# A change to a kernel

A Trainium2 kernel in Tile for eight cores. Each change is traced through the code before it is run; then its result is given, and at the end why.

## The inputs

The reference program's inputs, by name, type and shape, before any split over the cores:

~~~text
x: bfloat16 [128, 128, 512]
adj: bfloat16 [128, 128, 128]
L0_gnn_W: bfloat16 [8, 512, 64]
L0_gnn_b: bfloat16 [8, 64]
L0_gnn_a_self: bfloat16 [8, 64]
L0_gnn_a_neigh: bfloat16 [8, 64]
L1_gnn_W1: bfloat16 [1024, 512]
L1_gnn_b1: bfloat16 [1024]
L1_gnn_gamma: bfloat16 [1024]
L1_gnn_beta: bfloat16 [1024]
L1_gnn_W2: bfloat16 [512, 1024]
L1_gnn_b2: bfloat16 [512]
~~~

## The kernel

This version passes the check below.

~~~python
from concourse import mybir
import concourse.bass as bass
from concourse.libnrt import PhysicalAddress, get_dma_mask_from_physical, logical_to_physical_core_id
BF = mybir.dt.bfloat16
F32 = mybir.dt.float32
A = mybir.AluOpType
ACT = mybir.ActivationFunctionType
ET = mybir.EngineType
NB = 16
G = 2
NG = NB // G
SAFE = 50.0
RG = [list(range(8))]
def input_shard_spec():
    ax = ("core_a", "core_b", "hbm")
    return {"x": (ax, None, None), "adj": (ax, None, None)}
def kernel(tc, ins, outs):
    nc = tc.nc
    x, adj = ins["x"], ins["adj"]
    W, b0 = ins["L0_gnn_W"], ins["L0_gnn_b"]
    a_s, a_n = ins["L0_gnn_a_self"], ins["L0_gnn_a_neigh"]
    W1, b1 = ins["L1_gnn_W1"], ins["L1_gnn_b1"]
    gam, bet = ins["L1_gnn_gamma"], ins["L1_gnn_beta"]
    W2, b2 = ins["L1_gnn_W2"], ins["L1_gnn_b2"]
    out = outs[0]
    V, S, P_, T, SP = nc.vector, nc.scalar, nc.gpsimd, nc.tensor, nc.sync
    def bc(ap, shape):
        return ap.to_broadcast(shape)
    with (
        tc.tile_pool(name="const", bufs=1) as cp,
        tc.tile_pool(name="work", bufs=2) as wp,
        tc.tile_pool(name="ppz", bufs=2, space=bass.MemoryType.PSUM) as ppz,
        tc.tile_pool(name="pmm", bufs=2, space=bass.MemoryType.PSUM) as pmm,
        tc.tile_pool(name="slow", bufs=1) as sp,
        tc.tile_pool(name="pacc", bufs=1, space=bass.MemoryType.PSUM) as pacc,
        tc.tile_pool(name="php", bufs=2, space=bass.MemoryType.PSUM) as php,
        tc.tile_pool(name="dram", bufs=1, space=bass.MemoryType.DRAM) as dp,
    ):
        every = {ET.PE, ET.SP, ET.DVE, ET.Activation, ET.Pool}
        order = tc.manual_schedule(engines=every)
        order.__enter__()
        wz = cp.tile([128, 256], BF, name="wz")
        def keep_warm(n):
            pt = pacc.tile([128, 2, 512], F32, name="acc")
            for _ in range(n):
                T.matmul(pt[:, 0, 0:256], lhsT=wz[:, 0:128], rhs=wz[:], start=True, stop=True)
        ident = cp.tile([128, 128], BF, name="ident")
        identf = cp.tile([128, 128], F32, name="identf")
        V.memset(identf[:], 0.0)
        V.memset(wz[:], 0.5)
        keep_warm(9)
        P_.affine_select(out=identf[:], in_=identf[:], compare_op=A.not_equal, fill=1.0, base=0,
                         pattern=[[-1, 128]], channel_multiplier=1)
        V.tensor_copy(out=ident[:], in_=identf[:])
        ones1 = cp.tile([128, 1], BF, name="ones1")
        V.memset(ones1[:], 1.0)
        epsc = cp.tile([128, 1], F32, name="epsc")
        V.memset(epsc[:], 1e-5)
        mhalf = cp.tile([128, 1], F32, name="mhalf")
        V.memset(mhalf[:], -0.5)
        warm = cp.tile([128, 1], F32, name="warm")
        S.activation(out=warm[:], in_=epsc[:], func=ACT.Exp)
        Ab = cp.tile([128, 8, 2, 2], BF, name="Ab")
        V.memset(Ab[:], 0.0)
        w1 = cp.tile([128, NB, 2], BF, name="w1")
        V.memset(w1[:], 1.0)
        hTs = []
        for i in range(2):
            h_ = cp.tile([128, 8, G, 130], BF, name=f"hT{i}")
            V.memset(h_[:, :, :, 128:130], 1.0)
            hTs.append(h_)
        xs = [cp.tile([128, G, 512], BF, name=f"x{g}") for g in range(NG)]
        Wsb = cp.tile([128, 8, 4, 64], BF, name="Wsb")
        W1n = cp.tile([128, 8, 512], BF, name="W1n")
        W2n = cp.tile([128, 4, 1024], BF, name="W2n")
        b0B = cp.tile([128, 512], BF, name="b0B")
        b2B = cp.tile([128, 512], BF, name="b2B")
        An = cp.tile([128, NB, 128], BF, name="An")
        avec = cp.tile([16, 2, 64], BF, name="avec")
        cvec = cp.tile([24, 128], BF, name="cvec")
        wrow = cp.tile([NB, 128], BF, name="wrow")
        xv = x.rearrange("(g n) c d -> g c n d", n=G)
        adv = adj.rearrange("n c e -> c n e")
        W1v = W1.rearrange("(a p) d -> p a d", p=128)
        SP.dma_start(xs[0][:], xv[0])
        SP.dma_start(avec[0:8, :, :], bc(a_s[:, :].unsqueeze(1), [8, 2, 64]))
        SP.dma_start(avec[8:16, :, :], bc(a_n[:, :].unsqueeze(1), [8, 2, 64]))
        P_.dma_start(wrow[:], adj[:, 0, :])
        P_.dma_start(cvec[0:8, :], b1.rearrange("(k p) -> k p", p=128))
        P_.dma_start(cvec[8:16, :], gam.rearrange("(k p) -> k p", p=128))
        P_.dma_start(cvec[16:24, :], bet.rearrange("(k p) -> k p", p=128))
        SP.dma_start(Wsb[:].rearrange("p h k u -> p h (k u)"), W.rearrange("h (p k) u -> p h (k u)", k=4))
        SP.dma_start(An[:, 0:4, :], adv[:, 0:4, :])
        SP.dma_start(b0B[:], b0.rearrange("h u -> (h u)").partition_broadcast(128))
        SP.dma_start(xs[1][:], xv[1])
        SP.dma_start(W1n[:, 0:4, :], W1v[:, 0:4, :])
        SP.dma_start(W1n[:, 4:8, :], W1v[:, 4:8, :])
        SP.dma_start(xs[2][:], xv[2])
        SP.dma_start(xs[3][:], xv[3])
        SP.dma_start(W2n[:], W2.rearrange("(a p) h -> p a h", p=128))
        SP.dma_start(xs[4][:], xv[4])
        gsc = cp.tile([128, 8, 2], BF, name="gsc")
        rows = cp.tile([2, 512], BF, name="rows")
        sel = cp.tile([2, 2, 128], BF, name="sel")
        V.tensor_copy(out=sel[:], in_=bc(ident[0:2, 0:2].unsqueeze(2), [2, 2, 128]))
        xTs = [cp.tile([128, 4, G, 128], BF, name=f"xT{g}") for g in range(NG)]
        def xpose(g, act=False):
            for n in range(G):
                pt = ppz.tile([128, 4, 128], BF, name="pz") if n else pmm.tile([128, 4, 128], BF, name="mm")
                xk = xs[g][:, n, :].rearrange("p (f k) -> p k f", k=4)
                for k in range(4):
                    T.transpose(pt[:, k, :], xk[:, k, :], ident[:])
                if n == 0 or act:
                    S.copy(out=xTs[g][:, :, n, :], in_=pt[:])
                else:
                    V.tensor_copy(out=xTs[g][:, :, n, :], in_=pt[:])
        Wa = cp.tile([128, 4, 16], BF, name="Wa")
        WT = cp.tile([128, 4, 4, 128], BF, name="WT")
        ccol = cp.tile([128, 24], F32, name="ccol")
        def wa_part():
            pa_ = php.tile([128, 16], BF, name="hp")
            T.transpose(pa_[:], avec[:].rearrange("p a u -> p (a u)"), ident[0:16, 0:16])
            for k2 in range(2):
                rows = slice(64 * k2, 64 * k2 + 64)
                V.tensor_copy(out=Ab[rows, :, k2, :], in_=pa_[rows, :].rearrange("p (t h) -> p h t", t=2))
            for c in range(4):
                pt = ppz.tile([128, 4, 128], BF, name="pz") if c > 1 else pmm.tile([128, 4, 128], BF, name="mm")
                for m in range(4):
                    h, kp = 2 * c + m // 2, m % 2
                    T.transpose(pt[:, m, :], Wsb[:, h, 2 * kp:2 * kp + 2, :].rearrange("p k u -> p (k u)"), ident[:])
                if c % 2:
                    S.copy(out=WT[:, c], in_=pt[:])
                else:
                    V.tensor_copy(out=WT[:, c], in_=pt[:])
        def wa_sum():
            pw = php.tile([128, 8, 2, 4], F32, name="hp")
            for h in range(8):
                for kp in range(2):
                    T.matmul(pw[:, h, kp, :], lhsT=WT[:, h // 2, 2 * (h % 2) + kp, :],
                             rhs=Ab[:, h].rearrange("p k t -> p (k t)"), start=True, stop=True)
            for t in range(2):
                V.tensor_copy(out=Wa[:, :, 8 * t:8 * t + 8],
                              in_=pw[:].rearrange("p h kp (k t) -> p (kp k) h t", t=2)[:, :, :, t])
        sc = cp.tile([128, NB, 16], F32, name="sc")
        E8 = cp.tile([128, NB, 8, 2], BF, name="E8")
        E2 = cp.tile([128, NB, 8], BF, name="E2")
        Fb = [cp.tile([128, 4, 8, 128], BF, name=f"F{q}") for q in range(4)]
        def scores(b0_, nb):
            ps = php.tile([128, nb, 16], F32, name="hp")
            for j in range(nb):
                g, n = (b0_ + j) // G, (b0_ + j) % G
                for k in range(4):
                    T.matmul(ps[:, j, :], lhsT=xTs[g][:, k, n, :], rhs=Wa[:, k, :], start=k == 0, stop=k == 3)
            scs = cp.tile([128, nb, 8], F32, name=f"scs{b0_}")
            V.tensor_copy(out=scs[:], in_=ps[:, :, 0:8])
            V.tensor_copy(out=sc[:, b0_:b0_ + nb, :], in_=ps[:])
            return scs
        def factors(b0_, nb, scs):
            ns = slice(b0_, b0_ + nb)
            pst = php.tile([8 * nb, 128], F32, name="hp")
            T.transpose(pst[:], scs[:].rearrange("p a b -> p (a b)"), identf[:])
            Fr = cp.tile([8 * nb, 128], BF, name=f"Fr{b0_}")
            S.activation(out=Fr[:], in_=pst[:], func=ACT.Exp, scale=-0.8)
            S.activation(out=E8[:, ns], in_=bc(sc[:, ns, 8:16].unsqueeze(3), [128, nb, 8, 2]), func=ACT.Exp, scale=0.8)
            S.activation(out=E2[:, ns, :], in_=sc[:, ns, 8:16], func=ACT.Exp, scale=0.2)
            return Fr
        fds = {}
        def rows_out(b0_, nb, Fr):
            fds[b0_] = fd = dp.tile([8 * nb, 128], BF, name=f"fd{b0_}")
            SP.dma_start(fd[:], Fr[:])
        def rows_in(b0_, nb):
            fd = fds[b0_]
            for a in range(0, nb, 2):
                j = (b0_ + a) % 4
                SP.dma_start(Fb[b0_ // 4][:, j:j + 2].rearrange("p a h i -> p (a h i)"),
                             fd[8 * a:8 * a + 16, :].rearrange("a i -> (a i)").partition_broadcast(128))
        def rows_dma(b0_, nb, Fr):
            rows_out(b0_, nb, Fr)
            rows_in(b0_, nb)
        def rows_pe(b0_, Fr):
            for a in range(2):
                for hh in range(2):
                    pf = ppz.tile([128, 4, 128], F32, name="pz") if a else pmm.tile([128, 4, 128], F32, name="mm")
                    for m in range(4):
                        r = 8 * a + 4 * hh + m
                        T.matmul(pf[:, m, :], lhsT=bc(ident[0:16, r:r + 1], [16, 128]), rhs=Fr[:], start=True, stop=True)
                    (S.copy if hh else V.tensor_copy)(out=Fb[b0_ // 4][:, (b0_ + a) % 4, 4 * hh:4 * hh + 4, :], in_=pf[:])
        def flag_a(b0_, nb):
            mx = cp.tile([128, 1], F32, name=f"mx{b0_}")
            V.tensor_reduce(out=mx[:], in_=sc[:, b0_:b0_ + nb, :], axis=mybir.AxisListType.XY, op=A.max,
                            apply_absolute_value=True)
            return mx
        def flag_b(b0_, mx):
            pm = php.tile([1, 128], F32, name="hp")
            T.transpose(pm[:], mx[:], identf[:])
            mr = cp.tile([1, 1], F32, name=f"mr{b0_}")
            V.tensor_reduce(out=mr[:], in_=pm[:], axis=mybir.AxisListType.X, op=A.max)
            fl = cp.tile([1, 1], mybir.dt.int32, name=f"fl{b0_}")
            V.tensor_scalar(out=fl[:], in0=mr[:], scalar1=SAFE, scalar2=None, op0=A.is_le)
            return fl
        H = cp.tile([128, NB, 128], BF, name="H")
        HT = cp.tile([128, NB, 128], BF, name="HT")
        GT = cp.tile([128, NB, 128], BF, name="GT")
        Be = cp.tile([128, NB], F32, name="Be")
        G1 = cp.tile([128, NB], F32, name="G1")
        def guarded_recip(dst, src):
            msk = wp.tile([128, 4, 2], F32, name="msk")
            V.tensor_scalar(out=msk[:], in0=src, scalar1=0.0, scalar2=None, op0=A.is_gt)
            V.tensor_scalar(out=dst, in0=src, scalar1=1e-30, scalar2=None, op0=A.max)
            V.reciprocal(out=dst, in_=dst)
            V.tensor_tensor(out=dst, in0=dst, in1=msk[:], op=A.mult)
        def edge_w():
            pc = php.tile([128, NB], BF, name="hp")
            T.transpose(pc[:], wrow[:], ident[0:NB, 0:NB])
            V.tensor_copy(out=w1[:, :, 0], in_=pc[:])
        def small_cols():
            pc = php.tile([128, 24], BF, name="hp")
            T.transpose(pc[:], cvec[:], ident[0:24, 0:24])
            V.tensor_copy(out=ccol[:], in_=pc[:])
            V.tensor_scalar(out=gsc[:, :, 0], in0=ccol[:, 16:24], scalar1=0.5, scalar2=None, op0=A.mult)
            V.tensor_scalar(out=gsc[:, :, 1], in0=ccol[:, 8:16], scalar1=-1.0 / 1024, scalar2=None, op0=A.mult)
        def adj_h(q):
            ns = slice(4 * q, 4 * q + 4)
            V.tensor_scalar(out=H[:, ns, :], in0=An[:, ns, :], scalar1=0.0, scalar2=None, op0=A.not_equal)
        def adj_ht(q):
            ns = slice(4 * q, 4 * q + 4)
            p1 = pmm.tile([128, 4, 128], F32, name="mm")
            for j in range(4):
                T.matmul(p1[:, j, :], lhsT=H[:, 4 * q + j, :], rhs=ident[:], start=True, stop=True)
            S.copy(out=HT[:, ns, :], in_=p1[:])
        dgs, Us = {}, {}
        def adj_deg(q):
            ns = slice(4 * q, 4 * q + 4)
            pd = php.tile([128, 4, 4], F32, name="hp")
            for j in range(4):
                T.matmul(pd[:, j, 2:3], lhsT=H[:, 4 * q + j, :], rhs=ones1[:], start=True, stop=True)
                T.matmul(pd[:, j, 0:2], lhsT=HT[:, 4 * q + j, :], rhs=w1[:, 4 * q + j, :], start=True, stop=True)
            dd = wp.tile([128, 4, 2], F32, name="dd")
            guarded_recip(dd[:], pd[:, :, 0:3:2])
            V.tensor_copy(out=Be[:, ns], in_=dd[:, :, 1])
            V.tensor_tensor(out=G1[:, ns], in0=dd[:, :, 0], in1=pd[:, :, 1], op=A.mult)
            dg = wp.tile([128, 4, 128], BF, name="dg", bufs=2)
            for j in range(4):
                V.tensor_scalar(out=dg[:, j, :], in0=ident[:], scalar1=dd[:, j, 0:1], scalar2=None, op0=A.mult)
            dgs[q] = dg
        def adj_u_pe(q):
            dg = dgs.pop(q)
            Us[q] = p2 = ppz.tile([128, 4, 128], F32, name="pz")
            for j in range(4):
                T.matmul(p2[:, j, :], lhsT=H[:, 4 * q + j, :], rhs=dg[:, j, :], start=True, stop=True)
        def adj_u_out(q):
            ns = slice(4 * q, 4 * q + 4)
            p2 = Us.pop(q)
            U = wp.tile([128, 4, 128], BF, name="U", bufs=2)
            V.tensor_tensor(out=U[:], in0=p2[:], in1=bc(Be[:, ns].unsqueeze(2), [128, 4, 128]), op=A.mult)
            Us[q] = U
        def adj_u(q):
            adj_u_pe(q)
            adj_u_out(q)
        def adj_g(q):
            ns = slice(4 * q, 4 * q + 4)
            U = Us.pop(q)
            p3 = ppz.tile([128, 4, 128], F32, name="pz")
            for j in range(4):
                T.matmul(p3[:, j, :], lhsT=HT[:, 4 * q + j, :], rhs=U[:, j, :], start=True, stop=True)
            S.copy(out=GT[:, ns, :], in_=p3[:])
        W1T = cp.tile([128, 4, 1024], BF, name="W1T")
        W2T = cp.tile([128, 8, 512], BF, name="W2T")
        vB = cp.tile([128, 2, 512], BF, name="vB")
        def w1_t(hb):
            pt = php.tile([128, 4, 128], BF, name="hp") if hb % 2 else ppz.tile([128, 4, 128], BF, name="pz")
            for k in range(4):
                T.transpose(pt[:, k, :], W1n[:, hb, k * 128:(k + 1) * 128], ident[:])
            S.copy(out=W1T[:, :, hb * 128:(hb + 1) * 128], in_=pt[:])
        def w2_t(hb):
            pt = php.tile([128, 4, 128], BF, name="hp") if hb % 2 else ppz.tile([128, 4, 128], BF, name="pz")
            for o4 in range(4):
                T.transpose(pt[:, o4, :], W2n[:, o4, hb * 128:(hb + 1) * 128], ident[:])
            V.tensor_copy(out=W2T[:, hb, :], in_=pt[:].rearrange("p a b -> p (a b)"))
        def w1s(*hbs):
            for hb in hbs:
                w1_t(hb)
        def w2s(*hbs):
            for hb in hbs:
                w2_t(hb)
        def w2_rows():
            pr = php.tile([2, 512], F32, name="hp")
            for hb in range(8):
                T.matmul(pr[:], lhsT=gsc[:, hb, :], rhs=W2T[:, hb, :], start=hb == 0, stop=hb == 7)
            S.copy(out=rows[:], in_=pr[:])
        def w2_spread(t):
            pv = php.tile([128, 512], F32, name="hp")
            T.matmul(pv[:], lhsT=sel[:, t, :], rhs=rows[:], start=True, stop=True)
            S.copy(out=vB[:, t, :], in_=pv[:])
        def w2_centre(*hbs):
            for hb in hbs:
                if hb > 4:
                    S.activation(out=W2T[:, hb, :], in_=W2T[:, hb, :], func=ACT.Identity, scale=ccol[:, 8 + hb:9 + hb])
                    P_.tensor_tensor(out=W2T[:, hb, :], in0=W2T[:, hb, :], in1=vB[:, 1, :], op=A.add)
                else:
                    V.scalar_tensor_tensor(out=W2T[:, hb, :], in0=W2T[:, hb, :], scalar=ccol[:, 8 + hb:9 + hb],
                                           in1=vB[:, 1, :], op0=A.mult, op1=A.add)
        sT = dp.tile([NB, 16, 128], F32, name="sT")
        mT = dp.tile([NB, 8, 128], F32, name="mT")
        def guard(fl, b0_, nb, last):
            rv = nc.values_load(fl[0:1, 0:1], engines=[ET.DVE, ET.Activation, ET.SP], min_val=0, max_val=1)
            with tc.If(rv < 1):
                for b in range(b0_, b0_ + nb):
                    SP.dma_start(sT[b].rearrange("k j -> j k"), sc[:, b, :])
                    nBt = sp.tile([128, 8, 128], F32, name="sl0")
                    SP.dma_start(nBt[:].rearrange("p h j -> p (h j)"),
                                 sT[b, 8:16].rearrange("h j -> (h j)").partition_broadcast(128))
                    big = sp.tile([128, 128], F32, name="big")
                    V.tensor_scalar(out=big[:], in0=An[:, b, :], scalar1=0.0, scalar2=-1e30, op0=A.is_equal, op1=A.mult)
                    V.tensor_tensor(out=nBt[:], in0=nBt[:], in1=bc(big[:].unsqueeze(1), [128, 8, 128]), op=A.add)
                    m8 = sp.tile([128, 8], F32, name="m8")
                    V.tensor_reduce(out=m8[:], in_=nBt[:], axis=mybir.AxisListType.X, op=A.max)
                    V.tensor_tensor(out=m8[:], in0=m8[:], in1=sc[:, b, 0:8], op=A.add)
                    V.scalar_tensor_tensor(out=m8[:], in0=m8[:], scalar=0.2, in1=m8[:], op0=A.mult, op1=A.max)
                    SP.dma_start(mT[b].rearrange("h i -> i h"), m8[:])
                    sB = sp.tile([128, 8, 128], F32, name="sl0")
                    SP.dma_start(sB[:].rearrange("p h i -> p (h i)"),
                                 sT[b, 0:8].rearrange("h i -> (h i)").partition_broadcast(128))
                    mB = sp.tile([128, 8, 128], F32, name="sl1")
                    SP.dma_start(mB[:].rearrange("p h i -> p (h i)"), mT[b].rearrange("h i -> (h i)").partition_broadcast(128))
                    V.tensor_tensor(out=sB[:], in0=sB[:], in1=bc(sc[:, b, 8:16].unsqueeze(2), [128, 8, 128]), op=A.add)
                    V.scalar_tensor_tensor(out=sB[:], in0=sB[:], scalar=0.2, in1=sB[:], op0=A.mult, op1=A.max)
                    V.tensor_tensor(out=sB[:], in0=sB[:], in1=mB[:], op=A.subtract)
                    V.tensor_scalar(out=sB[:], in0=sB[:], scalar1=0.0, scalar2=None, op0=A.min)
                    S.activation(out=Fb[b // 4][:, b % 4], in_=sB[:], func=ACT.Exp)
                V.memset(E8[:, b0_:b0_ + nb], 0.0)
                V.memset(E2[:, b0_:b0_ + nb], 1.0)
                if last:
                    S.activation(out=warm[:], in_=epsc[:], func=ACT.Sqrt)
        stages = [dp.tile([8, 128 * 512], BF, name=f"stage{b}") for b in range(NB)]
        D = {}
        def tl(key, b, shape, dt=BF, bufs=2):
            D[key, b] = wp.tile(shape, dt, name=key, bufs=bufs)
            return D[key, b]
        def feats(b):
            g, n = b // G, b % G
            D["pf", b] = pf = pmm.tile([128, 512], F32, name="mm")
            for k in range(4):
                T.matmul(pf[:], lhsT=xTs[g][:, k, n, :], rhs=Wsb[:, :, k, :], start=k == 0, stop=k == 3)
            fr = tl("fr", b, [128, 8, 64])
            S.copy(out=fr[:], in_=pf[:].rearrange("p (h u) -> p h u", u=64))
        def bias(b):
            fb = tl("fb", b, [128, 512])
            P_.tensor_tensor(out=fb[:], in0=D["fr", b][:].rearrange("p h u -> p (h u)"), in1=b0B[:], op=A.add)
        def fe(b):
            if ("fb", b) not in D:
                bias(b)
            fb = D["fb", b]
            fe = tl("fe", b, [128, 8, 66], bufs=3)
            P_.tensor_copy(out=fe[:, :, 64], in_=E2[:, b, :])
            P_.tensor_tensor(out=fe[:, :, 0:64], in0=fb[:].rearrange("p (h u) -> p h u", u=64),
                             in1=bc(E2[:, b, :].unsqueeze(2), [128, 8, 64]), op=A.mult)
        def probs(b):
            Pm = tl("Pm", b, [128, 8, 128])
            V.tensor_tensor(out=Pm[:].rearrange("p h (i t) -> p h i t", t=2),
                            in0=Fb[b // 4][:, b % 4].rearrange("p h (i t) -> p h i t", t=2),
                            in1=bc(E8[:, b].unsqueeze(2), [128, 8, 64, 2]), op=A.max)
        def mask_probs(b):
            Pm = D["Pm", b]
            Pq = tl("Pq", b, [128, 8, 128])
            V.tensor_tensor(out=Pq[:], in0=Pm[:], in1=bc(HT[:, b, :].unsqueeze(1), [128, 8, 128]), op=A.mult)
        def attend(b):
            fe, Pq = D["fe", b], D["Pq", b]
            D["acc", b] = acc = pacc.tile([128, 2, 512], F32, name="acc")
            for h in range(8):
                T.matmul(acc[:, h // 4, (h % 4) * 65:(h % 4) * 65 + 65], lhsT=Pq[:, h, :], rhs=fe[:, h, 0:65], start=True, stop=True)
        def stats(key, b, z):
            V.bn_stats(out=tl(key + "s", b, [128, 6], F32)[:], in_=z)
        def aggr(key, b):
            V.bn_aggr(out=tl(key + "m", b, [128, 2], F32)[:], in_=D[key + "s", b][:])
        def root(key, b, var):
            r = tl(key + "r", b, [128, 1], F32)
            if key == "a" and b < 4:
                P_.tensor_scalar(out=r[:], in0=var, scalar1=1e-5, scalar2=None, op0=A.add)
                P_.tensor_tensor(out=r[:], in0=r[:], in1=mhalf[:], op=A.pow)
            else:
                S.activation(out=r[:], in_=var, func=ACT.Sqrt, bias=epsc[:])
        def rstd(key, b):
            r = D[key + "r", b]
            if key == "a" and b < 4:
                return r[:]
            V.reciprocal(out=r[:], in_=r[:])
            return r[:]
        def acc_out(b):
            rl = tl("rl", b, [128, 2, 256])
            S.activation(out=rl[:].rearrange("p a (h u) -> p a h u", u=64),
                         in_=D["acc", b][:, :, 0:260].rearrange("p a (h u) -> p a h u", u=65)[:, :, :, 0:64], func=ACT.Relu)
        def ln1_r(b):
            r = tl("r", b, [128, 2, 4, 2])
            with nc.allow_low_precision(reason="one rounding of the softmax scale, as fine as the bf16 rows it scales"):
                V.reciprocal(out=r[:], in_=bc(D["acc", b][:, :, 64:260:65].unsqueeze(3), [128, 2, 4, 2]))
        def ln1_t(b):
            V.tensor_tensor(out=tl("t", b, [128, 512])[:].rearrange("p (h i t) -> p h i t", h=8, t=2),
                            in0=D["rl", b][:].rearrange("p a (h i t) -> p (a h) i t", h=4, t=2),
                            in1=bc(D["r", b][:].rearrange("p a h t -> p (a h) t").unsqueeze(2), [128, 8, 32, 2]), op=A.mult)
        def ln1_z(b):
            V.tensor_tensor(out=tl("z1", b, [128, 512])[:], in0=D["t", b][:], in1=xs[b // G][:, b % G, :], op=A.add)
        def ln1_s(b):
            stats("a", b, D["z1", b][:])
        def ln1_g(b):
            aggr("a", b)
        def ln1_b(b):
            root("a", b, D["am", b][:, 1:2])
        def ln1_c(b):
            V.tensor_scalar(out=tl("y", b, [128, 512], bufs=5)[:], in0=D["z1", b][:], scalar1=D["am", b][:, 0:1],
                            scalar2=rstd("a", b), op0=A.subtract, op1=A.mult)
        def resid(b):
            rn, rn2 = tl("rn", b, [128, 512]), tl("rn2", b, [128, 512])
            S.activation(out=rn[:], in_=vB[:, 0, :], func=ACT.Identity, scale=G1[:, b:b + 1])
            P_.tensor_tensor(out=rn2[:], in0=rn[:], in1=b2B[:], op=A.add)
            P_.tensor_tensor(out=tl("yb", b, [128, 512], bufs=3)[:], in0=D["y", b][:], in1=rn2[:], op=A.add)
        def spread(b):
            g, n = b // G, b % G
            if n == 0:
                tl("GyT", g, [128, 4, G, 128])
            D["pg", b] = pg = php.tile([128, 4, 128], F32, name="hp")
            for k in range(4):
                T.matmul(pg[:, k, :], lhsT=D["y", b][:, k * 128:(k + 1) * 128], rhs=GT[:, b, :], start=True, stop=True)
        def spread_out(b):
            S.copy(out=D["GyT", b // G][:, :, b % G, :], in_=D["pg", b][:])
        def hidden(g, *hbs):
            hT, gy = hTs[g % 2], D["GyT", g]
            for hb in hbs:
                ph = php.tile([128, G * 128], F32, name="hp")
                for k in range(4):
                    T.matmul(ph[:], lhsT=W1T[:, k, hb * 128:(hb + 1) * 128], rhs=gy[:, k].rearrange("p n c -> p (n c)"),
                             start=k == 0, stop=k == 3)
                S.activation(out=hT[:, hb, :, 0:128], in_=ph[:].rearrange("p (n c) -> p n c", c=128), func=ACT.Relu,
                             bias=ccol[:, hb:hb + 1])
        def second_a(b):
            hT, n = hTs[b // G % 2], b % G
            D["pz", b] = pz = ppz.tile([128, 512], F32, name="pz")
            D["gr", b] = gr = php.tile([128, 129], F32, name="hp")
            for hb in range(4):
                T.matmul(pz[:], lhsT=hT[:, hb, n, 0:128], rhs=W2T[:, hb, :], start=hb == 0, stop=False)
            for hb in range(8):
                T.matmul(gr[:], lhsT=hT[:, hb, n, 0:128], rhs=hT[:, hb, n, 0:129], start=hb == 0, stop=hb == 7)
        def second_b(b):
            hT, n = hTs[b // G % 2], b % G
            for hb in range(4, 8):
                T.matmul(D["pz", b][:], lhsT=hT[:, hb, n, 0:128], rhs=W2T[:, hb, :], start=False, stop=hb == 7)
        def inner_s(b):
            tl("ss", b, [128, 4], F32)
            V.scalar_tensor_tensor(out=tl("junk", b, [128, 128])[:], in0=D["gr", b][:, 0:128], scalar=1.0 / 1024, in1=ident[:],
                                   op0=A.mult, op1=A.mult, accum_out=D["ss", b][:, 0:1])
            V.tensor_scalar(out=D["ss", b][:, 1:2], in0=D["gr", b][:, 128:129], scalar1=1.0 / 1024, scalar2=None, op0=A.mult)
        def inner_v(b):
            ss = D["ss", b]
            V.scalar_tensor_tensor(out=ss[:, 2:3], in0=ss[:, 1:2], scalar=ss[:, 1:2], in1=ss[:, 0:1], op0=A.mult, op1=A.subtract)
        def inner_m(b):
            ss = D["ss", b]
            V.tensor_scalar(out=ss[:, 2:3], in0=ss[:, 2:3], scalar1=-1.0, scalar2=0.0, op0=A.mult, op1=A.max)
        def inner_b(b):
            root("h", b, D["ss", b][:, 2:3])
        def inner_c(b):
            rstd("h", b)
        def scale_z(b):
            S.activation(out=tl("z", b, [128, 512])[:], in_=D["pz", b][:], func=ACT.Identity, scale=D["hr", b][:])
        def finish(b):
            D["pq", b] = pq = pmm.tile([128, 512], F32, name="mm")
            T.matmul(pq[:], lhsT=GT[:, b, :], rhs=D["z", b][:], start=True, stop=True)
        def ln2_q(b):
            q = tl("q", b, [128, 512])
            V.scalar_tensor_tensor(out=q[:], in0=D["yb", b][:], scalar=2.0, in1=D["pq", b][:], op0=A.mult, op1=A.add)
        def ln2_s(b):
            stats("q", b, D["q", b][:])
        def ln2_g(b):
            aggr("q", b)
        def ln2_b(b):
            root("q", b, D["qm", b][:, 1:2])
        def ln2_c(b):
            g, n = b // G, b % G
            if n == 0:
                tl("ot", g, [128, G, 512], bufs=3)
            V.tensor_scalar(out=D["ot", g][:, n, :], in0=D["q", b][:], scalar1=D["qm", b][:, 0:1], scalar2=rstd("q", b),
                            op0=A.subtract, op1=A.mult)
        ob = out.rearrange("(r b) c d -> r b c d", b=NB)
        def send(b):
            o = D["ot", b // G][:, b % G, :]
            for arm in tc.SwitchCoreId([ET.Pool, ET.SP], n=128):
                me = arm.logical % 8
                root = logical_to_physical_core_id(arm.logical - me, arm.node_id_4, trn_type="TRN2")
                if me == 0:
                    if b == 0:
                        cc.wait_entry_barrier(synchronizes=[s[:] for s in stages])
                    SP.dma_start(ob[0, b], o)
                    inc = 0
                    for r in range(1, 8):
                        src = logical_to_physical_core_id(arm.logical + r, arm.node_id_4, trn_type="TRN2")
                        inc += bin(get_dma_mask_from_physical(src, root)).count("1")
                    cc.wait_inc(cc.sems[b], inc, acquire=[stages[b][:]])
                    SP.dma_start(ob[1:8, b].rearrange("r c d -> r (c d)"), stages[b][1:8])
                else:
                    pa = PhysicalAddress.from_phys(root, node_id=arm.node_id_4)
                    cc.remote_dma(stages[b][me].rearrange("(c d) -> c d", c=128), o,
                                  remote_sem=cc.sems[b], pid=pa.pnc, routing_id=pa.rid,
                                  dma_engine_mask=get_dma_mask_from_physical(arm.pa.phys, root))
        def do(*steps):
            for f, b in steps:
                if 0 <= b < NB:
                    f(b)
        def hid(g, *hbs):
            if 0 <= g < NG:
                hidden(g, *hbs)
        def half_b2():
            V.tensor_scalar(out=b2B[:], in0=b2B[:], scalar1=0.5, scalar2=None, op0=A.mult)
        late = {}
        def flag2():
            late["mx"] = flag_a(4, 12)
        fill = {
            (0, 4): lambda: (adj_deg(1),),
            (0, 5): lambda: (adj_u(1), adj_h(2)),
            (1, 0): lambda: adj_g(1),
            (1, 2): lambda: adj_ht(2),
            (1, 5): lambda: adj_deg(2),
            (2, 1): lambda: (adj_u(2), adj_h(3)),
            (2, 3): lambda: adj_g(2),
            (3, 2): lambda: adj_ht(3),
            (3, 5): lambda: adj_deg(3),
            (4, 1): lambda: adj_u(3),
            (4, 3): lambda: adj_g(3),
        }
        def before():
            xpose(0)
            keep_warm(4)
            wa_part()
            edge_w()
            adj_h(0)
            adj_ht(0)
            wa_sum()
            adj_deg(0)
            do((feats, 0), (bias, 0))
            s0 = scores(0, 2)
            xpose(1)
            F0 = factors(0, 2, s0)
            s2 = scores(2, 2)
            mx = flag_a(0, 4)
            keep_warm(3)
            rows_pe(0, F0)
            fl = flag_b(0, mx)
            late["F2"] = factors(2, 2, s2)
            adj_u_pe(0)
            return fl
        def start():
            do((probs, 0), (mask_probs, 0), (fe, 0))
            adj_u_out(0)
            w1s(0)
            do((feats, 1), (bias, 1), (fe, 1))
            rows_out(2, 2, late["F2"])
            SP.dma_start(xs[5][:], xv[5])
            SP.dma_start(xs[6][:], xv[6])
            rows_in(2, 2)
            SP.dma_start(xs[7][:], xv[7])
            SP.dma_start(An[:, 4:16, :], adv[:, 4:16, :])
            SP.dma_start(b2B[:], b2[:].partition_broadcast(128))
            w1s(1)
            keep_warm(4)
            do((attend, 0), (acc_out, 0), (ln1_r, 0), (probs, 1), (mask_probs, 1))
            w1s(2, 3)
            adj_g(0)
            do((ln1_t, 0), (ln1_z, 0), (ln1_s, 0), (ln1_g, 0), (ln1_b, 0))
            w1s(4)
            do((attend, 1), (acc_out, 1), (ln1_r, 1))
            w1s(5)
            do((ln1_t, 1), (ln1_z, 1), (ln1_c, 0), (ln1_s, 1), (ln1_g, 1), (ln1_b, 1))
            w1s(6, 7)
            small_cols()
            xpose(2, True)
            keep_warm(8)
            do((spread, 0), (spread_out, 0), (feats, 2), (fe, 2))
            w2s(0, 1)
            keep_warm(4)
            do((ln1_c, 1), (spread, 1), (spread_out, 1), (probs, 2), (mask_probs, 2))
        def first():
            w2s(2, 3)
            hid(0, 0, 1)
            xpose(3, True)
            hid(0, 2, 3)
            do((attend, 2), (acc_out, 2), (probs, 3), (mask_probs, 3), (ln1_r, 2), (feats, 3), (fe, 3))
            w2s(4, 5)
            hid(0, 4, 5)
            w2s(6, 7)
            do((ln1_t, 2), (ln1_z, 2), (ln1_s, 2), (ln1_g, 2), (ln1_b, 2))
            hid(0, 6, 7)
            w2_rows()
            s4 = scores(4, 4)
            do((attend, 3), (acc_out, 3), (ln1_r, 3), (ln1_c, 2))
            w2_spread(1)
            xpose(4, True)
            w2_centre(0, 5, 1)
            do((ln1_t, 3), (ln1_z, 3), (ln1_s, 3), (ln1_g, 3), (ln1_b, 3))
            rows_dma(4, 4, factors(4, 4, s4))
            w2_centre(6, 2, 3)
            xpose(5, True)
            do((second_a, 0))
            s8 = scores(8, 4)
            xpose(6, True)
            w2_centre(7, 4)
            do((inner_s, 0), (inner_v, 0), (inner_m, 0), (ln1_c, 3))
            rows_dma(8, 4, factors(8, 4, s8))
            xpose(7)
            do((second_b, 0))
            s12 = scores(12, 4)
            mx = flag_a(4, 12)
            rows_dma(12, 4, factors(12, 4, s12))
            late["fl"] = flag_b(4, mx)
            do((inner_b, 0))
            w2_spread(0)
            half_b2()
            adj_h(1)
            adj_ht(1)
            do((resid, 0))
        def group(g):
            def slot(i):
                fill.get((g, i), lambda: None)()
            a, b = g * G, g * G + 1
            a1, b1, a2, b2, a0, b0_ = a + 2, b + 2, a + 4, b + 4, a - 2, b - 2
            last = g >= NG - 1
            if g:
                do((fe, b1))
            slot(0)
            hid(g, 0, 1)
            slot(6)
            do((attend, a1), (acc_out, a1), (ln1_r, a1))
            if g < NG:
                do((ln2_b, a0), (ln2_c, a0), (send, a0))
            do((ln1_t, a1), (ln1_z, a1))
            slot(1)
            hid(g, 2, 3)
            do((finish, b0_), (ln2_q, b0_), (ln1_s, a1), (ln2_s, b0_), (ln1_g, a1), (ln2_g, b0_))
            hid(g, 4, 5)
            if last:
                do((ln2_b, b0_), (ln2_c, b0_), (send, b0_))
            slot(2)
            do((attend, b1), (acc_out, b1))
            hid(g, 6, 7)
            do((ln1_b, a1), (ln1_r, b1), (ln1_c, a1), (ln1_t, b1), (ln1_z, b1))
            if not last:
                do((ln2_b, b0_))
            do((resid, a))
            slot(3)
            do((second_a, a), (inner_s, a), (ln1_s, b1), (inner_v, a), (ln1_g, b1))
            if not last:
                do((ln2_c, b0_), (send, b0_))
            do((inner_m, a), (ln1_b, b1), (inner_b, a), (second_b, a))
        def group_b(g):
            def slot(i):
                fill.get((g, i), lambda: None)()
            a, b = g * G, g * G + 1
            a1, b1, a2, b2, a0, b0_ = a + 2, b + 2, a + 4, b + 4, a - 2, b - 2
            last = g >= NG - 1
            slot(4)
            do((spread, a1), (spread_out, a1), (feats, a2), (probs, a2), (ln1_c, b1), (inner_c, a), (scale_z, a))
            do((fe, a2), (mask_probs, a2))
            do((second_a, b), (inner_s, b))
            if last:
                do((inner_v, b), (inner_m, b), (inner_b, b), (finish, a), (ln2_q, a), (ln2_s, a), (second_b, b), (resid, b), (inner_c, b), (scale_z, b),
                   (ln2_g, a), (ln2_b, a), (ln2_c, a), (send, a))
                return
            do((spread, b1), (spread_out, b1), (inner_v, b), (resid, b), (second_b, b), (inner_m, b),
               (inner_b, b), (probs, b2), (inner_c, b), (mask_probs, b2), (scale_z, b))
            slot(5)
            do((finish, a), (ln2_q, a), (ln2_s, a), (ln2_g, a), (feats, b2))
        fl0 = before()
        order.__exit__(None, None, None)
        guard(fl0, 0, 4, False)
        with tc.manual_schedule(engines=every):
            start()
            first()
        guard(late["fl"], 4, 12, True)
        with tc.collective(replica_groups=RG, shared_outs=[s[:] for s in stages], sems=NB) as cc:
            with tc.manual_schedule(engines=every):
                group_b(0)
                for g in range(1, NG + 1):
                    group(g)
                    group_b(g)
~~~

## The check

Each version is built for the chip and then run in the instruction-level simulator with its race detector on. The run must end, and the outputs must be finite and agree with the reference within bounds. A version can fail by a data race, a semaphore race, a deadlock, NaN or inf, wrong values, a read of memory that it has not written, or a refusal by the build. The simulator fills memory that was never written with NaN and refuses most reads of bytes that still belong to an earlier tile. Tile gives a tile its slot at its first write; tiles of one tag take their slots in the order in which the code first writes them, while other ready work may be reordered; a deadlock over slots is found when the kernel is built.

## Change 1, to the kernel above

~~~diff
--- before.py
+++ after.py
@@ -292,17 +292,15 @@
             pv = php.tile([128, 512], F32, name="hp")
             T.matmul(pv[:], lhsT=sel[:, t, :], rhs=rows[:], start=True, stop=True)
             S.copy(out=vB[:, t, :], in_=pv[:])
-        def w2_centre(*hbs):
+        def w2_scale():
+            for hb in range(8):
+                V.tensor_scalar(out=W2T[:, hb, :], in0=W2T[:, hb, :], scalar1=ccol[:, 8 + hb:9 + hb], scalar2=None, op0=A.mult)
+        def w2_centre(e, *hbs):
             for hb in hbs:
-                if hb > 4:
-                    S.activation(out=W2T[:, hb, :], in_=W2T[:, hb, :], func=ACT.Identity, scale=ccol[:, 8 + hb:9 + hb])
-                    P_.tensor_tensor(out=W2T[:, hb, :], in0=W2T[:, hb, :], in1=vB[:, 1, :], op=A.add)
-                else:
-                    V.scalar_tensor_tensor(out=W2T[:, hb, :], in0=W2T[:, hb, :], scalar=ccol[:, 8 + hb:9 + hb],
-                                           in1=vB[:, 1, :], op0=A.mult, op1=A.add)
+                e.tensor_tensor(out=W2T[:, hb, :], in0=W2T[:, hb, :], in1=vB[:, 1, :], op=A.add)
         sT = dp.tile([NB, 16, 128], F32, name="sT")
         mT = dp.tile([NB, 8, 128], F32, name="mT")
-        def guard(fl, b0_, nb, last):
+        def guard(fl, b0_, nb):
             rv = nc.values_load(fl[0:1, 0:1], engines=[ET.DVE, ET.Activation, ET.SP], min_val=0, max_val=1)
             with tc.If(rv < 1):
                 for b in range(b0_, b0_ + nb):
@@ -330,8 +328,7 @@
                     S.activation(out=Fb[b // 4][:, b % 4], in_=sB[:], func=ACT.Exp)
                 V.memset(E8[:, b0_:b0_ + nb], 0.0)
                 V.memset(E2[:, b0_:b0_ + nb], 1.0)
-                if last:
-                    S.activation(out=warm[:], in_=epsc[:], func=ACT.Sqrt)
+        late = {"exp": True}
         stages = [dp.tile([8, 128 * 512], BF, name=f"stage{b}") for b in range(NB)]
         D = {}
         def tl(key, b, shape, dt=BF, bufs=2):
@@ -375,14 +372,15 @@
             V.bn_aggr(out=tl(key + "m", b, [128, 2], F32)[:], in_=D[key + "s", b][:])
         def root(key, b, var):
             r = tl(key + "r", b, [128, 1], F32)
-            if key == "a" and b < 4:
+            if late.get("exp"):
+                late["pool", key, b] = True
                 P_.tensor_scalar(out=r[:], in0=var, scalar1=1e-5, scalar2=None, op0=A.add)
                 P_.tensor_tensor(out=r[:], in0=r[:], in1=mhalf[:], op=A.pow)
             else:
                 S.activation(out=r[:], in_=var, func=ACT.Sqrt, bias=epsc[:])
         def rstd(key, b):
             r = D[key + "r", b]
-            if key == "a" and b < 4:
+            if ("pool", key, b) in late:
                 return r[:]
             V.reciprocal(out=r[:], in_=r[:])
             return r[:]
@@ -459,6 +457,11 @@
             root("h", b, D["ss", b][:, 2:3])
         def inner_c(b):
             rstd("h", b)
+        def centre_z(b):
+            V.tensor_copy(out=tl("hs", b, [128, 1], F32)[:], in_=D["gr", b][:, 128:129])
+            zc = tl("zc", b, [128, 512], F32)
+            V.scalar_tensor_tensor(out=zc[:], in0=vB[:, 1, :], scalar=D["hs", b][:], in1=D["pz", b][:], op0=A.mult, op1=A.add)
+            D["pz", b] = zc
         def scale_z(b):
             S.activation(out=tl("z", b, [128, 512])[:], in_=D["pz", b][:], func=ACT.Identity, scale=D["hr", b][:])
         def finish(b):
@@ -509,14 +512,13 @@
                 hidden(g, *hbs)
         def half_b2():
             V.tensor_scalar(out=b2B[:], in0=b2B[:], scalar1=0.5, scalar2=None, op0=A.mult)
-        late = {}
         def flag2():
             late["mx"] = flag_a(4, 12)
         fill = {
-            (0, 4): lambda: (adj_deg(1),),
-            (0, 5): lambda: (adj_u(1), adj_h(2)),
-            (1, 0): lambda: adj_g(1),
-            (1, 2): lambda: adj_ht(2),
+            (1, 0): lambda: adj_deg(1),
+            (1, 1): lambda: adj_u(1),
+            (1, 3): lambda: (adj_g(1), adj_h(2)),
+            (1, 4): lambda: adj_ht(2),
             (1, 5): lambda: adj_deg(2),
             (2, 1): lambda: (adj_u(2), adj_h(3)),
             (2, 3): lambda: adj_g(2),
@@ -579,49 +581,58 @@
         def first():
             w2s(2, 3)
             hid(0, 0, 1)
-            xpose(3, True)
+            xpose(3)
+            do((probs, 3), (mask_probs, 3))
             hid(0, 2, 3)
-            do((attend, 2), (acc_out, 2), (probs, 3), (mask_probs, 3), (ln1_r, 2), (feats, 3), (fe, 3))
+            do((attend, 2), (acc_out, 2), (ln1_r, 2), (feats, 3), (fe, 3))
             w2s(4, 5)
             hid(0, 4, 5)
+            do((ln1_t, 2), (ln1_z, 2))
             w2s(6, 7)
-            do((ln1_t, 2), (ln1_z, 2), (ln1_s, 2), (ln1_g, 2), (ln1_b, 2))
+            xpose(4)
+            do((ln1_s, 2), (ln1_g, 2), (ln1_b, 2))
             hid(0, 6, 7)
+            s4 = scores(4, 4)
+            do((attend, 3), (acc_out, 3), (ln1_r, 3))
             w2_rows()
-            s4 = scores(4, 4)
-            do((attend, 3), (acc_out, 3), (ln1_r, 3), (ln1_c, 2))
-            w2_spread(1)
-            xpose(4, True)
-            w2_centre(0, 5, 1)
-            do((ln1_t, 3), (ln1_z, 3), (ln1_s, 3), (ln1_g, 3), (ln1_b, 3))
+            xpose(5, True)
+            w2_scale()
+            do((ln1_c, 2), (ln1_t, 3), (ln1_z, 3), (ln1_s, 3), (ln1_g, 3), (ln1_b, 3))
             rows_dma(4, 4, factors(4, 4, s4))
-            w2_centre(6, 2, 3)
-            xpose(5, True)
             do((second_a, 0))
             s8 = scores(8, 4)
+            w2_spread(1)
+            do((inner_s, 0), (inner_v, 0), (inner_m, 0), (inner_b, 0), (second_b, 0))
             xpose(6, True)
-            w2_centre(7, 4)
-            do((inner_s, 0), (inner_v, 0), (inner_m, 0), (ln1_c, 3))
             rows_dma(8, 4, factors(8, 4, s8))
-            xpose(7)
-            do((second_b, 0))
+            do((centre_z, 0), (ln1_c, 3), (spread, 2), (spread_out, 2))
+            xpose(7, True)
+            do((second_a, 1), (inner_c, 0), (scale_z, 0))
             s12 = scores(12, 4)
             mx = flag_a(4, 12)
             rows_dma(12, 4, factors(12, 4, s12))
             late["fl"] = flag_b(4, mx)
-            do((inner_b, 0))
+            do((spread, 3), (spread_out, 3), (inner_s, 1), (inner_v, 1), (inner_m, 1), (second_b, 1))
+            adj_h(1)
+            adj_ht(1)
             w2_spread(0)
             half_b2()
-            adj_h(1)
-            adj_ht(1)
-            do((resid, 0))
+            do((feats, 4), (bias, 4))
+        def rest():
+            late["exp"] = False
+            do((fe, 4), (probs, 4), (mask_probs, 4))
+            do((centre_z, 1), (inner_b, 1))
+            do((resid, 0), (feats, 5), (fe, 5), (inner_c, 1), (scale_z, 1), (probs, 5), (mask_probs, 5), (resid, 1))
+            do((finish, 0), (ln2_q, 0), (ln2_s, 0), (ln2_g, 0))
+            w2_centre(P_, 5, 6, 7)
+            w2_centre(V, 0, 1, 2, 3, 4)
         def group(g):
             def slot(i):
                 fill.get((g, i), lambda: None)()
             a, b = g * G, g * G + 1
             a1, b1, a2, b2, a0, b0_ = a + 2, b + 2, a + 4, b + 4, a - 2, b - 2
             last = g >= NG - 1
-            if g:
+            if g > 1:
                 do((fe, b1))
             slot(0)
             hid(g, 0, 1)
@@ -668,14 +679,14 @@
             do((finish, a), (ln2_q, a), (ln2_s, a), (ln2_g, a), (feats, b2))
         fl0 = before()
         order.__exit__(None, None, None)
-        guard(fl0, 0, 4, False)
+        guard(fl0, 0, 4)
         with tc.manual_schedule(engines=every):
             start()
             first()
-        guard(late["fl"], 4, 12, True)
+        guard(late["fl"], 4, 12)
         with tc.collective(replica_groups=RG, shared_outs=[s[:] for s in stages], sems=NB) as cc:
             with tc.manual_schedule(engines=every):
-                group_b(0)
+                rest()
                 for g in range(1, NG + 1):
                     group(g)
                     group_b(g)
~~~

### Trace

1. The hunks in order.
 - `w2_centre` splits into `w2_scale` (V, in place on W2T) and `w2_centre(e, ...)`, a plain add of vB[:,1].
 - `guard` loses `last` and the Sqrt warm-up; `late` moves up and starts with "exp".
 - `root`/`rstd` choose Pool or ACT by `late`, recorded under ("pool", key, b).
 - New `centre_z`: tags "hs" and "zc" (F32, two slots); rebinds D["pz", b].
 - `fill` moves quarter 1 and part of quarter 2 to later slots.
 - `first` is reordered and gains group 0 and group 1 work; `rest` replaces `group_b(0)`; `fe` at the head of `group` needs g > 1.

2. Is the algebra kept? Before, row j of W2T became gamma_j·W2 + v, with v = vB[:,1]. `second_a`/`second_b` for b = 0, 1 now use gamma_j·W2 alone, so the missing term is (sum over j of h_j)·v. `gr[:,128:129]` sums hT against the ones column `h_[:, :, :, 128:130]` over all eight hb: exactly that sum. `centre_z` adds `vB[:,1,:]*hs + pz`. `w2_rows` must see unscaled W2T: it comes before `w2_scale()`, and the in-place write waits for its reads. The centring adds stand in `rest`, after `second_b` 0 and 1; b = 2 is the first to use centred rows. The values agree apart from rounding.

3. Operands of `centre_z`: in0 vB in SBUF, scalar hs in SBUF, in1 pz in PSUM. The Trainium skill's PSUM page allows one PSUM tensor input per VectorE instruction; there is one, and the sum has been copied into `hs`. `scale_z` then reads F32 SBUF on ScalarE. `P_.tensor_tensor` on W2T and vB touches SBUF only.

4. Slots of "hp" (two). `second_a(0)` writes gr0, and its last reader is now `centre_z(0)`. Between them come scores(8), `w2_spread(1)` and the transpose of factors(8). If slots rotated, `w2_spread(1)` would need gr0's slot and wait for the copy of gr0 into `hs`; that copy needs no vB (only the add after it in `centre_z(0)` does), so even then there is no cycle. Do they rotate? In the passing code pz0 is written by `second_a(0)`, then xpose(6) and xpose(7) each take a "pz" tile before `second_b(0)`; rotation over two slots would give xpose(7) pz0's slot and lock. So a slot comes from the free set, as the scheduler describes. Here ps8 is freed by V's copies, pv takes it and is freed by the S copy into vB, and pst takes it next. `centre_z(0)` then frees gr0. gr1 likewise holds one slot from `second_a(1)` to `rest`; scores(12), factors(12), flag_b, spread 3 and `w2_spread(0)` follow one another through the other. Each is drained by V or S without waiting for gr1.

5. Slots of "pz" (two). pz0 lives from `second_a(0)` to `centre_z(0)`; xpose(6) uses the other. By xpose(7) both can be free. pz1 lives until `centre_z(1)` in `rest`, and no other "pz" tile is written between. In group(1), adj_u(1) and adj_g(1) both precede `second_a(2)`.

6. Engine orders around `centre_z(0)`. PE: second_a 0, scores 8, w2_spread(1), second_b 0, xpose 6, factors 8 transpose, spread 2. V: w2_scale, ln1 work, scores 8 copies, inner_s/v/m 0, centre_z 0, ln1_c 3. S: rows copy, xpose 5, factors 4, vB copy, xpose 6, factors 8, spread_out 2, xpose 7, scale_z 0. `second_a(0)` waits for w2_scale, earlier on V. `spread(2)` needs y2, earlier on V, and GT[:,2] from adj_g(0) in `start`. No wait points forward.

7. Is `probs(3)` early enough to lose a slot? Pm3 takes a slot whose reader mask_probs(1) has been issued. Pq3 displaces Pq1, whose attend is in `start`. Fb[0][:,3] comes from `rows_in(2, 2)`, HT from adj_ht(0).

8. `root`: ln1_b 0..3 and inner_b 0 run with "exp" True, on Pool; their `rstd` finds the key and returns r. inner_b(1) runs after `late["exp"] = False`, so Sqrt on S, and inner_c(1) does the reciprocal before scale_z(1). `late` is bound before any call. hr0 therefore holds the inverse root once, not twice.

9. What `group_b(0)` did against the new places. spread 2, 3; ln1_c 3; second 1; scale_z 0, 1: present. feats/fe/probs/mask 4 and 5: present, E2/E8/Fb reads all after the second guard. bias(4) precedes the guard but reads only fr and b0B; `fe(4)` finds ("fb",4). resid 0, 1; finish 0, ln2_q/s/g 0: in `rest`. fe5 is written there, so skipping it at g = 1 is right. Slots: fe has three, and fe4, fe5 displace fe1, fe2, already attended. y0..y3 fit five; yb0, yb1 fit three; z0, z1 fit two; GyT0, GyT1 fit two.

10. `fill`. adj_h(1), adj_ht(1) are in `first`; (1,0) adj_deg(1) writes G1[:,4:8] and dg; (1,1) adj_u(1); (1,3) adj_g(1), adj_h(2); (1,4) adj_ht(2); (1,5) adj_deg(2). First use of GT[:,4] is spread(4) in group_b(1), after (1,3). resid(4) is in group(2). mask_probs(8) is in group_b(2), after adj_ht(2). A middle trip, g = 2, is unchanged: adj_u(2) follows adj_deg(2).

11. SBUF growth per partition: zc 2×2048 plus hs 2×32 = 4160 bytes. Total, tiles padded to 32 bytes. Const: small tiles 1536, hT 8320, xs 16384, Wsb 4096, W1n and W2n 16384, b0B and b2B 2048, An 4096, avec/cvec/wrow 768, gsc/rows/sel 1568, xT 16384, Wa/WT/ccol 4320, sc/E8/E2 1792, F 32768, scs/Fr/flags 1984, H/HT/GT 12288, Be/G1 128, W1T/W2T/vB 18432: 143296. Work before: 53536. Slow: 8736. Sum 205568; with growth 209728, against about 212992 (224 less 16 KiB in the SBUF page). It fits by about 3,100. PSUM stays at 8 banks.

12. Dropping the warm Sqrt removes only a write of `warm`; nothing reads it afterwards. Table loads are placed by the compiler, as the ScalarE page states.

13. Weighing. Nothing found fails on a schedule. The riskiest access is `centre_z`'s late read of `gr` in a two-slot tag across `w2_spread(1)`; it closes because `S.copy(out=vB[:, t, :], in_=pv[:])` drains the other slot and slots come from the free set. Second is the narrow SBUF margin. The forecast is that the version passes.

Verdict before the run: it passes the check (chance of passing: 82 in 100).

### Result

The version passed the check.

## Why change 1 passed

A near version read memory that it had not written, or went out of bounds:

~~~text
concourse.bass_interp.WorkerFailure: Worker process crashed during simulation: 1 (exit code 1), 2 (exit code 1), 3 (exit code 1), 4 (exit code 1), 5 (exit code 1), 6 (exit code 1), 7 (exit code 1), 8 (exit code 1)
Worker 1 raised RuntimeError: Attempt to read data for sbuf tensor HT_211 (id: 56) accessed memory that's uninitialized
(The other workers' errors are in this exception's `raised`, and on stderr.)
~~~

From that version to this one:

~~~diff
--- before.py
+++ after.py
@@ -614,4 +614,6 @@
             late["fl"] = flag_b(4, mx)
             do((spread, 3), (spread_out, 3), (inner_s, 1), (inner_v, 1), (inner_m, 1), (second_b, 1))
+            adj_h(1)
+            adj_ht(1)
             w2_spread(0)
             half_b2()
@@ -622,6 +624,4 @@
             do((centre_z, 1), (inner_b, 1))
             do((resid, 0), (feats, 5), (fe, 5), (inner_c, 1), (scale_z, 1), (probs, 5), (mask_probs, 5), (resid, 1))
-            adj_h(1)
-            adj_ht(1)
             do((finish, 0), (ln2_q, 0), (ln2_s, 0), (ln2_g, 0))
             w2_centre(P_, 5, 6, 7)
@@ -633,5 +633,5 @@
             a1, b1, a2, b2, a0, b0_ = a + 2, b + 2, a + 4, b + 4, a - 2, b - 2
             last = g >= NG - 1
-            if g:
+            if g > 1:
                 do((fe, b1))
             slot(0)
~~~

The easiest place to break is `mask_probs`, which multiplies by `bc(HT[:, b, :].unsqueeze(1), [128, 8, 128])`. `rest` now runs `(mask_probs, 4)` and `(mask_probs, 5)`, which read `HT[:, 4]` and `HT[:, 5]`. Only `adj_ht(1)` writes those: its `ns` is 4 to 8, and it ends in `S.copy(out=HT[:, ns, :], in_=p1[:])`. It needs `adj_h(1)` first.

This version issues both in `first`, just before `w2_spread(0)`, so quarter 1 of `HT` is written before `rest` begins.

The near version put both in `rest`, after the two `mask_probs` calls and `(resid, 1)`. Its message says a read of `HT_211` "accessed memory that's uninitialized". It names no instruction, but in that version `mask_probs` 4 and 5 are the only reads of quarter 1 ahead of `adj_ht(1)`, and `mask_probs(4)` comes first. The other line that differs, `if g > 1:`, only spares a second `fe(5)` in `group(1)`; `fe` reads no `HT`, so that line cannot give this message. Tile tracks dependencies on earlier writes; a write issued later cannot feed an earlier read. That rule comes from the code's order and the message. `HT` is one `bufs=1` tile whose quarter 0 was already written, so the slot existed and only the bytes were missing.

The old kernel was protected by calling `adj_h(1)` and `adj_ht(1)` in `first`, ahead of `group_b(0)`.

On a chip (not run) the near version would multiply by whatever those bytes held.

The trace in hindsight. The forecast was right. The deciding fact is only half reached: step 10 notes that "adj_h(1), adj_ht(1) are in `first`", but ties `HT` only to `mask_probs(8)`. Step 9 checks `mask_probs` 4 and 5 for "E2/E8/Fb reads" and leaves out `HT`, the operand that failed in the near version. Step 13 ranks `gr` as the riskiest read instead.

Recounted, step 11 holds: 143296 + 53536 + 8736 = 205568, plus 4160 gives 209728, about 3,100 under about 212,800. Step 4 inferred free-set slots from the passing kernel's two "pz" tiles before `second_b(0)`; the pass is consistent with that. The pass settles the slot and space doubts for the build, and nothing about the chip.

To carry over. When a consumer such as `mask_probs` is moved into a new earlier block, list every operand it reads, slice by slice, and find the call that writes that slice before it in program order, even when the tile itself is already partly written.
